# A change to a kernel

A Trainium2 kernel in raw Bass. Each change is traced through the code before it is run; then its result is given, and at the end why.

## The inputs

The reference program's inputs, by name, type and shape:

~~~text
x: float32 [8, 1024, 1024]
ctx_512: float32 [8, 64, 256]
L0_xattn_Wq: float32 [1024, 1024]
L0_xattn_Wkv_expand: float32 [2048, 256]
L0_xattn_Wout: float32 [1024, 1024]
L0_ffn_weight: bfloat16 [1024, 1024]
~~~

## The kernel

This version passes the check below. Parts that the changes do not touch are left out, as marked.

~~~python
from contextlib import ExitStack
import concourse.bass as bass
from concourse import mybir
F32 = mybir.dt.float32
F16 = mybir.dt.float16
BF16 = mybir.dt.bfloat16
U32 = mybir.dt.uint32
ALU = mybir.AluOpType
ACT = mybir.ActivationFunctionType
AX = mybir.AxisListType
ROWS_MAX = bass.bass_isa.ReduceOp.max
P = 128
HD = 64
LN_EPS = 1e-5
E4M3_MAX = 448.0
AMAX_TO = 2.0 ** 13
M_SCALE = 2.0 ** -20
N_SCALE = 2.0 ** -14
XN_SCALE = 2.0 ** 10
# ... lines 20 to 25 stand in the diff
MASKED = -3.0e38
def xattn_ffn_kernel(nc, x, ctx, Wq, Wkv, Wout, Wffn, out):
    B, S, H = x.shape
    SK, L = ctx.shape[1:]
    NH = H // HD
    NP = NH // 2
    CT = H // P
    LT = L // P
    TB = S // P
    T = B * TB
    KEYS = B * SK
    HALF = 512
# ... lines 38 to 40 left out
    with ExitStack() as scope:
        def sb(name, shape, dt):
            return scope.enter_context(nc.sbuf_tensor(name, shape, dt))
        def sem(name):
            return scope.enter_context(nc.semaphore(name))
        x1_dram = nc.dram_tensor("x1_scratch", [T * P, H], F32, kind="Internal").ap()
        kv_dram = nc.dram_tensor("kv_scratch", [2, P, 2 * NP, KEYS], F16, kind="Internal").ap()
        wq_stack = sb("wq_stack", [P, NH, H], F16)
        wo_t = sb("wo_t", [P, 2, NP, H], F16)
        m_buf = sb("m_buf", [P, 2, CT, H], F16)
        n_buf = sb("n_buf", [P, 2, NP, H], F16)
# ... lines 52 to 54 left out
        w8_raw = sb("w8_raw", [P, CT, H], BF16)
        tile_space = sb("tile_space", [P, 13, H], F32)
        xa = [tile_space[:, i, :] for i in (0, 1)]
        xr = [tile_space[:, i, :] for i in (2, 3)]
        xn = xa
        x1 = [tile_space[:, i, :] for i in (6, 7)]
        dev = xr
        sub = tile_space[:, 9, :]
# ... lines 63 to 69 left out
        xt_buf = [halves(i) for i in (5, 8)]
        pt_buf = [halves(i) for i in (10, 11)]
        xt_blocks = [blocks(i) for i in (5, 8)]
        pt_blocks = [blocks(i) for i in (10, 11)]
        ident = sb("ident", [P, P], F32)
        ident_bf = sb("ident_bf", [P, P], BF16)
# ... lines 76 to 81 left out
        from_f16 = sb("from_f16", [P, 4], F32)
        score_scale = sb("score_scale", [P, 1], F32)
        out_scale = sb("out_scale", [P, 1], F32)
        small = sb("small", [P, 16], F32)
        stats_a = sb("stats_a", [P, 2, 6], F32)
        stats_b = sb("stats_b", [P, 2, 6], F32)
        mv_a = [sb(f"mv_a{i}", [P, 2], F32) for i in (0, 1)]
        mv_b = sb("mv_b", [P, 2], F32)
        veps = [sb(f"veps_x{i}", [P, 1], F32) for i in (0, 1)]
# ... lines 91 to 96 stand in the diff
        mean1 = sb("mean1", [P, T], F32)
# ... lines 98 to 105 stand in the diff
        ps_x = scope.enter_context(nc.psum_tensor("ps_x", [P, H], F32))
        ps_p = scope.enter_context(nc.psum_tensor("ps_p", [P, H], F32))
        def flat(t):
            return t[:].rearrange("p a b c -> p (a b c)")
        wq_f = flat(m_buf).bitcast(F32).rearrange("p (j c) -> p j c", c=H)
        wout_f = flat(n_buf).bitcast(F32).rearrange("p (a c) -> p a c", c=H)
        wkv_f = tile_space[:, 8:12, :].rearrange("p a (b l) -> p (a b) l", l=L)
        ctx_f = tile_space[:, 12, :].rearrange("p (a l) -> p a l", l=L)
        wkv_t = tile_space[:, 4:8, :].rearrange("p (a q) r -> p a (q r)", a=LT)
# ... lines 115 to 154 left out
        got_xr = [sem("got_xr0"), sem("got_xr1")]
# ... lines 156 to 162 left out
        p_lo = sem("p_lo")
# ... lines 164 to 166 left out
        grow_free = [sem("grow_free0"), sem("grow_free1")]
        s_full = sem("s_full")
# ... lines 169 to 171 left out
        o_full = sem("o_full")
        x1_ready = sem("x1_ready")
        a_stats = sem("a_stats")
        a_aggr = sem("a_aggr")
        b_stats = sem("b_stats")
        b_aggr = sem("b_aggr")
# ... lines 178 to 181 left out
        kept = sem("kept")
        mean_ready = sem("mean_ready")
        dev_ready = sem("dev_ready")
        x1_done = sem("x1_done")
        x1_stored = [sem("x1_stored0"), sem("x1_stored1")]
# ... lines 187 to 198 stand in the diff
        quant_ready = sem("quant_ready")
        g_done = sem("g_done")
        a_done = sem("a_done")
        got_x1 = [sem(f"got_x1_{i}") for i in range(8)]
# ... lines 203 to 205 left out
        r_ready = sem("r_ready")
        r_full = sem("r_full")
        rt_ready = sem("rt_ready")
        y_full = sem("y_full")
# ... lines 210 to 218 stand in the diff
        x2 = [tile_space[:, i, :] for i in range(X2)]
        flat_n = flat(n_buf)
        v_t, u_t, g_t, a_t = ([flat_n[:, i * 2048:(i + 1) * 2048].bitcast(F32) for i in (k, k + 1)] for k in (0, 2, 4, 6))
        r_t = [tile_space[:, 10, :].bitcast(BF16)[:, i * H:(i + 1) * H] for i in (0, 1)]
        rt_t = [tile_space[:, 11, :].bitcast(BF16)[:, i * H:(i + 1) * H] for i in (0, 1)]
        y_t = [tile_space[:, 12, :].bitcast(BF16)[:, i * H:(i + 1) * H] for i in (0, 1)]
        r_ps = [ps_x[:, 0:HALF].bitcast(BF16), ps_p[:, 0:HALF].bitcast(BF16)]
        y_ps = [ps_s, ps_o]
        slots0 = [ps_s, ps_o, ps_x, ps_p]
        USES0 = 13
        def is_step(tt, n):
# ... lines 230 to 235 stand in the diff
        block = scope.enter_context(nc.Block())
        def batch(eng, b, step, unroll=False):
            step(b, 0, 0, b * TB)
            if unroll:
                for tt in range(1, 5):
                    step(b, tt, tt % 2, b * TB + tt)
            else:
                with eng.Fori(0, 2) as j:
                    step(b, 2 * j + 1, 1, b * TB + 2 * j + 1)
                    step(b, 2 * j + 2, 0, b * TB + 2 * j + 2)
            for tt in range(5, TB):
                step(b, tt, tt % 2, b * TB + tt)
        @block.sync
        def _(sp):
# ... lines 250 to 262 left out
            for i in range(2):
                half = slice(4 * i, 4 * i + 4)
                sp.dma_start(wout_f[:, half, :], wout_rows[:, half, :]).then_inc(got_wout[i], 16)
            def load_x(to, got, t, e):
                sp.dma_start(to[e], x_rows[bass.ds(t * P, P), :]).then_inc(got[e], 16)
# ... lines 268 to 311 left out
            sp.wait_ge(p_lo, 1)
            turn_p(0, 0)
            sp.dma_start(w8_raw[:], Wffn.rearrange("(a p) c -> p a c", p=P)).then_inc(got_w8, 16)
            def next_k(b):
                sp.wait_ge(grow_full[1], uses(b - 1, 0, CT - 1) + 1)
# ... lines 317 to 319 left out
            def next_v(b):
                sp.wait_ge(grow_full[1], uses(b - 1, 1, CT - 1) + 1)
                load_v(lambda s, rows: kv_dram[s, rows, NP:NG, bass.ds(b * SK, SK)])
            def step(b, tt, e, t):
                known = isinstance(t, int)
                if not (known and t == 0):
                    sp.wait_ge(x1_ready, t + 1)
                    sp.dma_start(x1_dram[bass.ds((t - 1) * P, P), :], x1[1 - e]).then_inc(x1_stored[1 - e], 16)
                if is_step(tt, 0) and not (known and t >= T - TB):
                    next_k(b + 1)
                if is_step(tt, 5) and not (known and t >= T - TB):
                    next_v(b + 1)
                if not known or t + 2 < T:
                    sp.wait_ge(x_lo, t + 3)
                    if not known or t + 4 < T:
                        load_x(xa, got_xa, t + 4, e)
                    turn_x(t + 2, e)
                if not known or t + 1 < T:
# ... lines 338 to 347 stand in the diff
                sp.dma_start(x2[i], x1_dram[bass.ds(t * P, P), :]).then_inc(got_x1[i], 16)
            for t in range(2):
                load_x1(t, t)
            for e in range(2):
                sp.wait_ge(x1_stored[e], 16 * (T // 2))
            sp.wait_ge(x1_done, T)
# ... lines 354 to 371 left out
        def _(pool):
            nc.gpsimd.memset(ident[:], 0.0).then_inc(const_made, 1)
# ... lines 374 to 381 left out
            nc.gpsimd.tensor_copy(ident_bf[:], ident[:]).then_inc(const_made, 1)
            nc.gpsimd.memset(flat(v_diag), 0.0).then_inc(diag_zeroed, 1)
            for i in range(2):
                pool.wait_ge(amax_rows, i + 1)
                nc.gpsimd.partition_all_reduce(amax4_all[:, i:i + 1], amax4[:, i:i + 1], P, ROWS_MAX).then_inc(amax_done, 1)
            def inverse_deviation(t, e):
                pool.wait_ge(var_ready, t + 1)
# ... lines 389 to 400 stand in the diff
            pool.wait_ge(var1_ready, 1)
# ... lines 402 to 409 stand in the diff
                    nc.gpsimd.tensor_tensor(x2[i], x2[i], y_t[i % 2], ALU.add).then_inc(sum_ready, 1)
        @block.tensor
        def _(pe):
            use = [0]
# ... lines 414 to 421 left out
            to = next_slot()
            for lt in range(LT):
                for a in range(KEYS // P):
                    mm = nc.tensor.transpose(to[:, (lt * 4 + a) * P:(lt * 4 + a + 1) * P],
                                             ctx_f[:, a, lt * P:(lt + 1) * P], ident[:])
            mm.then_inc(turned, 1)
            def turn_wkv(q):
                pe.wait_ge(got_wkv[q], 16)
                to = next_slot()
                for lt in range(LT):
                    for a in range(4):
                        mm = nc.tensor.transpose(to[:, (lt * 4 + a) * P:(lt * 4 + a + 1) * P],
                                                 wkv_f[:, 4 * q + a, lt * P:(lt + 1) * P], ident[:])
                mm.then_inc(turned, 1)
            def expand(g2):
                to = next_slot()
                for half in range(2):
                    g = 2 * g2 + half
                    for lt in range(LT):
                        mm = nc.tensor.matmul(to[:, half * HALF:(half + 1) * HALF],
                                              wkv_t[:, lt, g * P:(g + 1) * P], ctx_t[:, lt, :],
                                              start=(lt == 0), stop=(lt == LT - 1))
                mm.then_inc(turned, 1)
# ... lines 445 to 450 left out
            def make_m(ct, n):
                to = grow_ps[ct % 2]
                if not is_step(n, 0):
                    pe.wait_ge(grow_free[ct % 2], n)
                for h in range(NH):
                    cols = to[:, h * SK:(h + 1) * SK]
                    w = wq_stack[:, h, ct * P:(ct + 1) * P]
                    nc.tensor.matmul(cols, w, k_hilo[:, h, :], start=True, stop=False)
                    mm = nc.tensor.matmul(cols, w, k_lohi[:, h, :], start=False, stop=True)
                mm.then_inc(grow_full[ct % 2], 1)
            def make_n(j, n):
                to = grow_ps[j % 2]
                pe.wait_ge(grow_free[j % 2], n)
                for i, (vs, ws) in enumerate(PASSES):
                    for half in range(2):
                        cols = slice(half * HALF, (half + 1) * HALF)
# ... lines 467 to 474 stand in the diff
                            mm = nc.tensor.matmul(to[:, cols], left[:, ls, c * P:(c + 1) * P], right[:, rs, c, cols],
                                                  start=(c == 0 and i == 0),
                                                  stop=(c == CT - 1 and i == len(PASSES) - 1))
                    if c == CT - 1:
                        mm.then_inc(full, 1)
                    weave(c + 1)
            def turn(to, tile, full, by=ident):
                for c in range(CT):
                    mm = nc.tensor.transpose(to[:, c * P:(c + 1) * P], tile[:, c * P:(c + 1) * P], by[:])
                mm.then_inc(full, 1)
            def turn_w8(a):
# ... lines 486 to 492 stand in the diff
                n_here = is_step(tt, 0)
                if n_here:
# ... lines 495 to 526 stand in the diff
                to = (ps_s, ps_o)[j % 2]
                for a in range(CT):
                    mm = nc.tensor.transpose(to[:, a * P:(a + 1) * P], wout_f[:, a, j * P:(j + 1) * P], ident[:])
                mm.then_inc(wt_full, 1)
            pe.wait_ge(turned_read, USES0)
# ... lines 532 to 537 left out
            for c in range(CT):
                make_m(c, c // 2)
                if c == 1:
                    pe.wait_ge(wout_sum, CT)
                if c >= 1:
                    turn_wout(c)
            pe.wait_ge(wt_free, NP - 1)
            for k in range(2):
# ... lines 546 to 554 stand in the diff
                if not first:
                    pe.wait_ge(rt_ready, t - 1)
                turn(r_ps[e], r_t[e], r_full, ident_bf)
            def linear(t, e, first, between=lambda: None):
# ... lines 559 to 561 left out
                for c in range(CT):
                    for half in range(2):
                        cols = slice(half * HALF, (half + 1) * HALF)
                        mm = nc.tensor.matmul(y_ps[e][:, cols], rt_t[e][:, c * P:(c + 1) * P], w8_t[:, c, cols],
                                              start=(c == 0), stop=(c == CT - 1))
                    if c == CT // 2:
# ... lines 568 to 573 stand in the diff
            turn_r(2, 0, False)
            linear(1, 1, True)
            with pe.Fori(1, T // 2 - 1) as j:
                turn_r(2 * j + 1, 1, False)
# ... lines 578 to 584 left out
        def _(act):
            def copy_out(n, to):
                act.wait_ge(turned, n + 1)
                nc.scalar.activation(to, slots0[n % 4][:].rearrange("p (a k) -> p a k", a=2),
                                     ACT.Copy).then_inc(turned_read, 1)
            def split_wq_hi(i):
                pairs = slice(2 * i, 2 * i + 2)
                nc.scalar.activation(wq_nat_hi[:, pairs, :], wq_f[:, pairs, :], ACT.Copy,
                                     scale=to_f16[:, 0:1]).then_inc(wq_hi, 1)
# ... lines 594 to 610 left out
            for i in range(2):
                part = slice(4 * i, 4 * i + 4)
                nc.scalar.activation(k_hi_t[:, part, :], k_f[:, part, :], ACT.Copy, scale=to_f16[:, 1:2]).then_inc(k_hi, 1)
# ... lines 614 to 623 left out
            def take_n(c, n):
                act.wait_ge(grow_full[c % 2], n + 1)
                nc.scalar.activation(n_buf[:, 0, c, :], grow_ps[c % 2][:], ACT.Copy,
                                     scale=N_SCALE).then_inc(grow_hi[c % 2], 1)
            def take_m(c, n):
                act.wait_ge(grow_full[c % 2], n + 1)
                nc.scalar.activation(m_buf[:, 0, c, :], grow_ps[c % 2][:], ACT.Copy,
                                     scale=M_SCALE).then_inc(grow_hi[c % 2], 1)
            def x_high(t, e):
# ... lines 633 to 635 left out
                nc.scalar.activation(x_rows2[:, 0, :], xn[e], ACT.Copy, scale=XN_SCALE).then_inc(x_hi, 1)
            def p_high(t):
                act.wait_ge(p_ready, t + 1)
                if not is_step(t, 0):
                    act.wait_ge(p_turned, 16 * t)
                nc.scalar.activation(p_rows2[:, 0, :], pr, ACT.Copy, scale=P_SCALE).then_inc(p_hi, 1)
            def exponentials(t):
                act.wait_ge(s_read, t + 1)
                nc.scalar.activation(ex, sub, ACT.Exp, scale=score_scale[:]).then_inc(exp_done, 1)
# ... lines 645 to 656 stand in the diff
                                     ACT.Copy).then_inc(w8_read, 1)
            def step(b, tt, e, t):
                known = isinstance(t, int)
                last = known and t >= T - TB
                grow_n = lambda c: take_n(c, uses(b, 1, c))
                if is_step(tt, 0):
                    if known and t == 0:
                        act.wait_ge(kv_stored, 64)
                    for c in range(2):
                        grow_n(c)
                if not (known and t == 0):
                    deviations(t - 1, 1 - e)
# ... lines 669 to 676 stand in the diff
                    for c in range(4, CT):
                        grow_n(c)
                if last and tt >= 1:
                    copy_w8(tt - 1)
                if not known or t + 1 < T:
                    exponentials(t + 1)
                grow = is_step(tt, TB - 2) and not last
                grow_m = lambda c: take_m(c, uses(b + 1, 0, c))
                if grow:
                    grow_m(0)
# ... lines 687 to 692 stand in the diff
            def take_wout(j):
                act.wait_ge(wt_full, j + 1)
                nc.scalar.activation(wo_t[:, 0, j, :], (ps_s, ps_o)[j % 2][:], ACT.Copy,
                                     scale=to_f16[:, 2:3]).then_inc(wt_hi, 1)
            act.wait_ge(scales_made, 3)
            for c in range(CT):
# ... lines 699 to 701 left out
                take_wout(c)
                if c == 4:
                    x_high(0, 0)
            x_high(1, 1)
# ... lines 706 to 717 stand in the diff
                    act.wait_ge(g_done, t - 1)
                nc.scalar.activation(u_t[e], x2[i], ACT.Identity, bias=quant_b20[:, bass.ds(t, 1)],
                                     scale=quant_a20[:, bass.ds(t, 1)]).then_inc(u_ready, 1)
                if e == 0 and not is_step(t, 0):
                    if not first:
                        act.wait_ge(a_done, t - 1)
                    nc.scalar.activation(v_t[e], x2[i], ACT.Identity, bias=quant_b[:, bass.ds(t, 1)],
                                         scale=quant_a[:, bass.ds(t, 1)]).then_inc(v_ready, 1)
            def copy_rt(t, e, first):
# ... lines 727 to 729 left out
                nc.scalar.activation(rt_t[e], r_ps[e], ACT.Copy).then_inc(rt_ready, 1)
            def scaled(t, e, first):
# ... lines 732 to 734 left out
                nc.scalar.activation(y_t[e], y_ps[e][:], ACT.Copy, scale=small[:, 8:9]).then_inc(y_ready, 1)
# ... lines 736 to 756 left out
        def _(dve):
            steps = [0]
            def then(ins):
                steps[0] += 1
                ins.then_inc(dve_step, 1)
                dve.wait_ge(dve_step, steps[0])
            def powers(cols, n):
# ... lines 764 to 768 left out
                nc.vector.reciprocal(to_f16[:, cols], from_f16[:, cols]).then_inc(scales_made, 1)
                dve.wait_ge(scales_made, n)
            for i in range(4):
                dve.wait_ge(got_wq[i], 16)
                nc.vector.tensor_reduce(small[:, 4 + i:5 + i], wq_f[:, 2 * i:2 * i + 2, :], AX.XY, ALU.max,
                                        apply_absolute_value=True).then_inc(dve_step, 1)
            steps[0] = 4
            dve.wait_ge(dve_step, steps[0])
            nc.vector.tensor_reduce(amax4[:, 0:1], small[:, 4:8], AX.X, ALU.max).then_inc(amax_rows, 1)
# ... lines 778 to 812 left out
            def x_low(t, e):
                dve.wait_ge(x_hi, t + 1)
                nc.vector.scalar_tensor_tensor(out=x_rows2[:, 1, :], in0=xn[e], scalar=XN_SCALE, in1=x_rows2[:, 0, :],
                                               op0=ALU.mult, op1=ALU.subtract).then_inc(x_lo, 1)
            def p_low(t):
                dve.wait_ge(p_hi, t + 1)
                nc.vector.scalar_tensor_tensor(out=p_rows2[:, 1, :], in0=pr, scalar=P_SCALE, in1=p_rows2[:, 0, :],
                                               op0=ALU.mult, op1=ALU.subtract).then_inc(p_lo, 1)
            def variance(t, e):
                dve.wait_ge(got_xa[e], (t - e) * 8 + 16)
                for half in range(2):
                    nc.vector.bn_stats(stats_a[:, half, :], xa[e][:, half * HALF:(half + 1) * HALF]).then_inc(a_stats, 1)
                dve.wait_ge(a_stats, 2 * t + 2)
                nc.vector.memset(wait_carrier[:], 0.0)
                nc.vector.bn_aggr(mv_a[e][:], stats_a[:].rearrange("p a b -> p (a b)")).then_inc(a_aggr, 1)
                dve.wait_ge(a_aggr, t + 1)
                nc.vector.tensor_scalar(veps[e][:], mv_a[e][:, 1:2], LN_EPS, None, ALU.add).then_inc(var_ready, 1)
            def normalise(t, e):
                dve.wait_ge(rstd_ready, t + 1)
                nc.vector.tensor_scalar(xn[e], xa[e], mv_a[e][:, 0:1], rstd[e][:], ALU.subtract,
                                        ALU.mult).then_inc(xn_ready, 1)
# ... lines 834 to 837 left out
            def mask_scores(t):
                dve.wait_ge(s_full, t + 1)
                nc.vector.tensor_tensor(heads(ps_s[:]), heads(ps_s[:]),
                                        causal[:].unsqueeze(1).to_broadcast([P, NH, SK]), ALU.add).then_inc(masked, 1)
            def maxima(t, masks=None):
                if masks is None:
                    dve.wait_ge(s_full, t + 1)
                else:
                    dve.wait_ge(masked, masks)
                nc.vector.tensor_reduce(hmax[:], heads(ps_s[:]), AX.X, ALU.max).then_inc(max_done, 1)
                dve.wait_ge(max_done, t + 1)
                nc.vector.tensor_tensor(heads(sub), heads(ps_s[:]), across(hmax[:]), ALU.subtract).then_inc(s_read, 1)
            def sums(t):
                dve.wait_ge(exp_done, t + 1)
                nc.vector.tensor_reduce(hsum[:], heads(ex), AX.X, ALU.add).then_inc(sum_done, 1)
            def probabilities(t):
# ... lines 854 to 856 left out
                nc.vector.tensor_tensor(heads(pr), heads(ex), across(hinv[:]), ALU.mult).then_inc(p_ready, 1)
            def residual(t, e, stored=True):
                dve.wait_ge(o_full, t + 1)
                dve.wait_ge(got_xr[e], (t - e) * 8 + 16)
                if stored:
                    dve.wait_ge(x1_stored[e], (t - e) * 8)
                nc.vector.scalar_tensor_tensor(out=x1[e], in0=ps_o[:], scalar=out_scale[:], in1=xr[e], op0=ALU.mult,
                                               op1=ALU.add).then_inc(x1_ready, 1)
            def statistics(t, e):
                dve.wait_ge(x1_ready, t + 2)
                for half in range(2):
                    nc.vector.bn_stats(stats_b[:, half, :], x1[e][:, half * HALF:(half + 1) * HALF]).then_inc(b_stats, 1)
                dve.wait_ge(b_stats, 2 * t + 2)
                nc.vector.memset(wait_carrier[:], 0.0)
                nc.vector.bn_aggr(mv_b[:], stats_b[:].rearrange("p a b -> p (a b)")).then_inc(b_aggr, 1)
                dve.wait_ge(b_aggr, t + 1)
                nc.vector.tensor_scalar(neg_mean[e][:], mv_b[:, 0:1], -1.0, None, ALU.mult).then_inc(mean_ready, 1)
                nc.vector.tensor_copy(mean1[:, bass.ds(t, 1)], mv_b[:, 0:1]).then_inc(kept, 1)
                nc.vector.tensor_scalar(var1[:, bass.ds(t, 1)], mv_b[:, 1:2], LN_EPS, None, ALU.add).then_inc(kept, 1)
# ... lines 876 to 898 stand in the diff
                ahead = not known or t + 2 < T
                here = is_step(tt, 0)
                grow_n = lambda c: take_n(c, uses(b, 1, c))
                grow_m = lambda c: take_m(c, uses(b + 1, 0, c))
                if not (known and t == 0):
                    residual(t - 1, 1 - e, stored=not (known and t < 3))
# ... lines 905 to 914 left out
                if not (known and t == 0):
                    peak(t - 1, 1 - e)
                if ahead:
                    normalise(t + 2, e)
                if here:
                    grow_n(3)
                if ahead:
                    x_low(t + 2, e)
# ... lines 923 to 930 stand in the diff
                        maxima(t + 1, masks=b + 2)
                    else:
                        maxima(t + 1)
                    sums(t + 1)
                grow = is_step(tt, TB - 2) and not last
                if grow:
                    grow_m(0)
                if not known or t + 1 < T:
                    probabilities(t + 1)
                if grow:
                    grow_m(1)
                if not known or t + 1 < T:
                    p_low(t + 1)
# ... lines 944 to 963 stand in the diff
                                               in1=wo_t[:, 0, j, :], op0=ALU.mult, op1=ALU.subtract).then_inc(wt_free, 1)
            dve.wait_ge(wout_sum, CT)
            nc.vector.tensor_reduce(amax4[:, 2:3], wout_sums[:], AX.X, ALU.add).then_inc(amax_rows, 1)
            powers(slice(2, 4), 3)
            then(nc.vector.tensor_scalar(out_scale[:], from_f16[:, 2:3], from_f16[:, 3:4],
                                         1.0 / (N_SCALE * P_SCALE), ALU.mult, ALU.mult))
            for c in range(CT):
# ... lines 971 to 982 left out
            nc.vector.scalar_tensor_tensor(out=v_lo_t, in0=v_f, scalar=to_f16[:, 3:4], in1=v_hi_t, op0=ALU.mult,
                                           op1=ALU.subtract).then_inc(v_split, 1)
            dve.wait_ge(kv_stored, 32)
            mask_scores(0)
            maxima(0, masks=1)
            sums(0)
# ... lines 989 to 1008 stand in the diff
            then(nc.vector.scalar_tensor_tensor(out=quant_b[:], in0=mean1[:], scalar=-1.0, in1=quant_a[:], op0=ALU.mult,
                                                op1=ALU.mult))
            nc.vector.tensor_scalar(small[:, 8:9], small[:, 6:7], small[:, 4:5], None, ALU.mult).then_inc(dve_step, 1)
            nc.vector.tensor_scalar(quant_a20, quant_a[:], ROUND_SHIFT, None, ALU.mult).then_inc(dve_step, 1)
            steps[0] += 2
            dve.wait_ge(dve_step, steps[0])
            nc.vector.tensor_scalar(quant_b20, quant_b[:], ROUND_SHIFT, None, ALU.mult).then_inc(quant_ready, 1)
            def constant_g(t, e, first=False):
# ... lines 1017 to 1019 left out
                nc.vector.tensor_scalar(g_t[e].bitcast(U32), u_t[e].bitcast(U32), EXPONENT_BITS, HALF_BIT,
                                        ALU.bitwise_and, ALU.bitwise_or).then_inc(g_done, 1)
            def value_v(t, i, first=False):
# ... lines 1023 to 1025 left out
                nc.vector.tensor_scalar(v_t[1], x2[i], quant_a[:, bass.ds(t, 1)], quant_b[:, bass.ds(t, 1)], ALU.mult,
                                        ALU.add).then_inc(v_odd, 1)
            def rounded(t, e, first=False):
# ... lines 1029 to 1031 left out
                nc.vector.scalar_tensor_tensor(out=r_t[e], in0=g_t[e], scalar=ROUND_LEAST, in1=a_t[e], op0=ALU.max,
                                               op1=ALU.subtract).then_inc(r_ready, 1)
            def two_tiles(base, i, before, last=False):
# ... lines 1035 to 1038 left out
                nc.vector.scalar_tensor_tensor(out=a_t[0], in0=g_t[0], scalar=ROUND_LEAST, in1=v_t[0], op0=ALU.max,
                                               op1=ALU.add).then_inc(a_done, 1)
# ... lines 1041 to 1048 left out
                nc.vector.scalar_tensor_tensor(out=a_t[1], in0=g_t[1], scalar=ROUND_LEAST, in1=v_t[1], op0=ALU.max,
                                               op1=ALU.add).then_inc(a_done, 1)
# ... lines 1051 to 1054 left out
            nc.vector.tensor_scalar(v_t[0], x2[0], quant_a[:, 0:1], quant_b[:, 0:1], ALU.mult, ALU.add).then_inc(v_ready, 1)
# ... lines 1056 to 1082 left out
~~~

## The check

Each version is built for the chip and then run in the instruction-level simulator with its race detector on. The run must end, and the outputs must be finite and agree with the reference within bounds. A version can fail by a data race, a semaphore race, a deadlock, NaN or inf, wrong values, a read of memory that it has not written, or a refusal by the build. The simulator fills memory that was never written with NaN and refuses most reads of bytes that still belong to an earlier tile.

## Change 1, to the kernel above

~~~diff
--- before.py
+++ after.py
@@ -20,6 +20,7 @@
 P_SCALE = 2.0 ** 14
 AMAX_FLOOR = 2.0 ** -40
 ROUND_SHIFT = 2.0 ** 20
+ROUND_UNDER = 2.0 ** 20 - 4.0
 ROUND_LEAST = 1.5 * 2.0 ** 14
 EXPONENT_BITS = 0x7F800000
 HALF_BIT = 0x00400000
@@ -91,6 +92,7 @@
         rstd = [sb(f"rstd_x{i}", [P, 1], F32) for i in (0, 1)]
         neg_mean = [sb(f"neg_mean{i}", [P, 1], F32) for i in (0, 1)]
         wait_carrier = sb("wait_carrier", [P, 1], F32)
+        w_amax = sb("w_amax", [P, CT], F32)
         hmax = sb("hmax", [P, NH], F32)
         hsum = sb("hsum", [P, NH], F32)
         hinv = sb("hinv", [P, NH], F32)
@@ -98,8 +100,10 @@
         var1 = sb("var1", [P, T], F32)
         rstd1 = sb("rstd1", [P, T], F32)
         peak1 = sb("peak1", [P, T], F32)
-        quant_a = sb("quant_a", [P, T], F32)
-        quant_b = sb("quant_b", [P, T], F32)
+        quant_ab = sb("quant_ab", [P, 2 * T], F32)
+        quant_a, quant_b = quant_ab[:, 0:T], quant_ab[:, T:2 * T]
+        w_spread = quant_ab[:, 0:P]
+        spread = tile_space[:, 9, 0:P]
         quant_a20, quant_b20 = ident[:, 0:T], ident[:, T:2 * T]
         ps_s = scope.enter_context(nc.psum_tensor("ps_s", [P, H], F32))
         ps_o = scope.enter_context(nc.psum_tensor("ps_o", [P, H], F32))
@@ -187,12 +191,17 @@
         var1_ready = sem("var1_ready")
         rstd1_ready = sem("rstd1_ready")
         got_w8 = sem("got_w8")
+        w_amax_part = sem("w_amax_part")
         w_amax_rows = sem("w_amax_rows")
-        w_amax_done = sem("w_amax_done")
+        w_amax_turned = sem("w_amax_turned")
         w_scale_made = sem("w_scale_made")
         w_quot = sem("w_quot")
+        w_value = sem("w_value")
+        w_magnitude = sem("w_magnitude")
         x_amax_rows = sem("x_amax_rows")
-        x_amax_done = sem("x_amax_done")
+        x_amax_turned = sem("x_amax_turned")
+        o_half = sem("o_half")
+        end_step = sem("end_step")
         w8_ready = sem("w8_ready")
         w8_full = sem("w8_full")
         w8_read = sem("w8_read")
@@ -210,9 +219,6 @@
         y_ready = sem("y_ready")
         sum_ready = sem("sum_ready")
         out_stored = [sem(f"out_stored{i}") for i in range(8)]
-        wq_flat = wq_stack[:].rearrange("p h c -> p (h c)")
-        w_tmp = [wq_flat[:, i * 2048:(i + 1) * 2048].bitcast(F32) for i in range(4)]
-        w8_q = [wq_flat[:, 8192 + i * H:8192 + (i + 1) * H].bitcast(BF16) for i in range(2)]
         w8_t = wo_t[:, 0].bitcast(BF16)
         w8_ps = [ps_p[:, 0:HALF].bitcast(BF16), ps_x[:, 0:HALF].bitcast(BF16)]
         X2 = 8
@@ -230,6 +236,8 @@
             return isinstance(tt, int) and tt == n
         QUAD = CT // 2
         grow_ps = [ps_p, ps_x]
+        AMAX_AT = {(0, 5): (0, 1), (0, 7): (2, 3), (1, 5): (4, 5), (1, 7): (6, 7)}
+        QUANT_AT = {(3 + a // 2, 2 + a % 2 * 2): a for a in range(CT)}
         def uses(b, grown, c):
             return b * CT + grown * QUAD + c // 2
         PASSES = ((0, 0), (0, 1), (1, 0))
@@ -338,10 +346,8 @@
                     sp.wait_ge(p_lo, t + 2)
                     load_x(xr, got_xr, t + 1, 1 - e)
                     turn_p(t + 1, 1 - e)
-            batch(sp, 0, step)
-            with sp.Fori(1, B - 1) as b:
-                batch(sp, b, step)
-            batch(sp, B - 1, step, unroll=True)
+            for b in range(B):
+                batch(sp, b, step, unroll=(b == B - 1))
             sp.wait_ge(x1_ready, T + 1)
             sp.dma_start(x1_dram[(T - 1) * P:T * P, :], x1[(T - 1) % 2]).then_inc(x1_stored[(T - 1) % 2], 16)
             def load_x1(t, i):
@@ -389,12 +395,7 @@
                 nc.gpsimd.tensor_tensor(rstd[e][:], veps[e][:], minus_half[:, 0:1], ALU.pow).then_inc(rstd_ready, 1)
             pool.wait_ge(amax_rows, 3)
             nc.gpsimd.partition_all_reduce(amax4_all[:, 2:4], amax4[:, 2:4], P, ROWS_MAX).then_inc(amax_done, 1)
-            with pool.Fori(0, TB // 2) as j:
-                inverse_deviation(2 * j, 0)
-                inverse_deviation(2 * j + 1, 1)
-            pool.wait_ge(w_amax_rows, 1)
-            nc.gpsimd.partition_all_reduce(small[:, 1:2], small[:, 0:1], P, ROWS_MAX).then_inc(w_amax_done, 1)
-            with pool.Fori(TB // 2, T // 2) as j:
+            with pool.Fori(0, T // 2) as j:
                 inverse_deviation(2 * j, 0)
                 inverse_deviation(2 * j + 1, 1)
             old, new = slice(0, T - TB), slice(T - TB, T)
@@ -402,8 +403,6 @@
             nc.gpsimd.tensor_tensor(rstd1[:, old], var1[:, old], minus_half[:, old], ALU.pow).then_inc(rstd1_ready, 1)
             pool.wait_ge(var1_ready, 2)
             nc.gpsimd.tensor_tensor(rstd1[:, new], var1[:, new], minus_half[:, new], ALU.pow).then_inc(rstd1_ready, 1)
-            pool.wait_ge(x_amax_rows, 1)
-            nc.gpsimd.partition_all_reduce(small[:, 3:4], small[:, 2:3], P, ROWS_MAX).then_inc(x_amax_done, 1)
             with pool.Fori(0, T // X2) as q:
                 for i in range(X2):
                     pool.wait_ge(y_ready, q * X2 + i + 1)
@@ -467,8 +466,9 @@
                         mm = nc.tensor.matmul(to[:, cols], v_diag[:, vs, j, :], wo_t[:, ws, j, cols],
                                               start=(i == 0), stop=(i == len(PASSES) - 1))
                 mm.then_inc(grow_full[j % 2], 1)
-            def split_product(to, left, right, full, weave=lambda c: None):
+            def split_product(to, left, right, full, weave=lambda c: None, ready=lambda c: None):
                 for c in range(CT):
+                    ready(c)
                     for i, (ls, rs) in enumerate(PASSES):
                         for half in range(2):
                             cols = slice(half * HALF, (half + 1) * HALF)
@@ -486,7 +486,7 @@
                 pe.wait_ge(w8_ready, a + 1)
                 if a >= 2:
                     pe.wait_ge(w8_read, a - 1)
-                turn(w8_ps[a % 2], w8_q[a % 2], w8_full, ident_bf)
+                turn(w8_ps[a % 2], w8_raw[:, a, :], w8_full, ident_bf)
             def step(b, tt, e, t):
                 known = isinstance(t, int)
                 last = known and t >= T - TB
@@ -495,32 +495,46 @@
                     pe.wait_ge(got_v, 64 * b + 64)
                 if not known or t + 1 < T:
                     m_last = is_step(tt, TB - 1)
-                    if m_last:
-                        for k in range(2):
-                            pe.wait_ge(grow_free[k], uses(b + 1, 0, CT - 2) + (k == 0))
                     pe.wait_ge(x_turned, 16 * t + 32)
                     pe.wait_ge(s_read, t + 1)
                     def between(c):
                         if n_here and c < CT:
                             make_n(c, uses(b, 1, c))
-                        if m_last and c == CT - 1:
-                            pe.wait_ge(grow_free[1], uses(b + 1, 0, CT - 1) + 1)
+                    def m_chunk(c):
+                        if m_last:
+                            pe.wait_ge(grow_free[c % 2], uses(b + 1, 0, c) + 1)
                     between(0)
-                    split_product(ps_s, xt_buf[1 - e], m_buf, s_full, between)
+                    split_product(ps_s, xt_buf[1 - e], m_buf, s_full, between, m_chunk)
                 if last and tt >= 1:
                     turn_w8(tt - 1)
-                if n_here:
-                    for k in range(2):
-                        pe.wait_ge(grow_free[k], uses(b, 1, CT - 1) + 1)
+                if b == 2 and is_step(tt, 5):
+                    pe.wait_ge(w_amax_rows, 1)
+                    nc.tensor.transpose(ps_x[:, 0:P], w_spread, ident[:]).then_inc(w_amax_turned, 1)
                 pe.wait_ge(p_turned, 16 * t + 16)
                 pe.wait_ge(x1_ready, t + 1)
                 if is_step(tt, TB - 2) and not last:
                     pe.wait_ge(got_k, 128 * b + 256)
+                    if b == 2:
+                        pe.wait_ge(w_scale_made, 1)
+                    if b >= 3:
+                        pe.wait_ge(w8_ready, 2 * (b - 2))
                     def next_m(c):
                         make_m(c - 1, uses(b + 1, 0, c - 1))
                     split_product(ps_o, pt_buf[e], n_buf, o_full, next_m)
+                elif known and t == T - 1:
+                    for half in range(2):
+                        cols = slice(half * HALF, (half + 1) * HALF)
+                        for c in range(CT):
+                            for i, (ls, rs) in enumerate(PASSES):
+                                mm = nc.tensor.matmul(ps_o[:, cols], pt_buf[e][:, ls, c * P:(c + 1) * P],
+                                                      n_buf[:, rs, c, cols], start=(c == 0 and i == 0),
+                                                      stop=(c == CT - 1 and i == len(PASSES) - 1))
+                        mm.then_inc((o_half, o_full)[half], 1)
                 else:
-                    split_product(ps_o, pt_buf[e], n_buf, o_full)
+                    def n_chunk(c):
+                        if n_here:
+                            pe.wait_ge(grow_free[c % 2], uses(b, 1, c) + 1)
+                    split_product(ps_o, pt_buf[e], n_buf, o_full, ready=n_chunk)
             def turn_wout(j):
                 if j >= 2:
                     pe.wait_ge(wt_free, j - 1)
@@ -546,9 +560,8 @@
                 pe.wait_ge(grow_free[k], QUAD)
             pe.wait_ge(x_turned, 16)
             split_product(ps_s, xt_buf[0], m_buf, s_full)
-            with pe.Fori(0, B - 1) as b:
-                batch(pe, b, step)
-            batch(pe, B - 1, step, unroll=True)
+            for b in range(B):
+                batch(pe, b, step, unroll=(b == B - 1))
             turn_w8(CT - 1)
             def turn_r(t, e, first):
                 pe.wait_ge(r_ready, t + 1)
@@ -568,6 +581,8 @@
                         between()
                 mm.then_inc(y_full, 1)
             pe.wait_ge(w8_read, CT)
+            pe.wait_ge(x_amax_rows, 1)
+            nc.tensor.transpose(ps_x[:, 0:P], spread, ident[:]).then_inc(x_amax_turned, 1)
             pe.wait_ge(x1_ready, T + 1)
             turn_r(0, 0, True)
             linear(0, 0, True, lambda: turn_r(1, 1, True))
@@ -645,12 +660,16 @@
             def deviations(t, e):
                 act.wait_ge(mean_ready, t + 1)
                 nc.scalar.activation(dev[e], x1[e], ACT.Abs, bias=neg_mean[e][:]).then_inc(dev_ready, 1)
-            def quotients(a):
-                if a == 0:
-                    act.wait_ge(w_scale_made, 1)
-                else:
+            def quotients(a, t):
+                act.wait_ge(w_scale_made, 1)
+                act.wait_ge(p_lo, t + 1)
+                if a > 0:
                     act.wait_ge(w8_ready, a)
-                nc.scalar.activation(w_tmp[0], w8_raw[:, a, :], ACT.Copy, scale=small[:, 5:6]).then_inc(w_quot, 1)
+                nc.scalar.activation(sub, w8_raw[:, a, :], ACT.Copy, scale=small[:, 5:6]).then_inc(w_quot, 1)
+            def w_magnitudes(a, t):
+                act.wait_ge(w_value, a + 1)
+                act.wait_ge(p_lo, t + 2)
+                nc.scalar.activation(sub, ps_p[:], ACT.Abs, scale=ROUND_UNDER).then_inc(w_magnitude, 1)
             def copy_w8(a):
                 act.wait_ge(w8_full, a + 1)
                 nc.scalar.activation(w8_t[:, :, a * P:(a + 1) * P], w8_ps[a % 2].rearrange("p (c o) -> p c o", c=CT),
@@ -669,8 +688,9 @@
                 if is_step(tt, 0):
                     for c in range(2, 4):
                         grow_n(c)
-                if last:
-                    quotients(tt)
+                piece = QUANT_AT.get((b, tt))
+                if piece is not None:
+                    quotients(piece, t)
                 if not known or t + 2 < T:
                     x_high(t + 2, e)
                 if is_step(tt, 0):
@@ -687,6 +707,8 @@
                     grow_m(1)
                 if not known or t + 1 < T:
                     p_high(t + 1)
+                if piece is not None:
+                    w_magnitudes(piece, t)
                 if grow:
                     for c in range(2, CT):
                         grow_m(c)
@@ -706,12 +728,9 @@
             nc.scalar.activation(v_hi_t, v_f, ACT.Copy, scale=to_f16[:, 3:4]).then_inc(v_hi, 1)
             exponentials(0)
             p_high(0)
-            batch(act, 0, step)
-            with act.Fori(1, B - 1) as b:
-                batch(act, b, step)
-            batch(act, B - 1, step, unroll=True)
+            for b in range(B):
+                batch(act, b, step, unroll=True)
             copy_w8(CT - 1)
-            deviations(T - 1, 1)
             def values(t, i, e, first):
                 act.wait_ge(got_x1[i], (t - i) * (16 // X2) + 16)
                 if not first:
@@ -876,23 +895,19 @@
             def peak(t, e):
                 dve.wait_ge(dev_ready, t + 1)
                 nc.vector.tensor_reduce(peak1[:, bass.ds(t, 1)], dev[e], AX.X, ALU.max).then_inc(x1_done, 1)
-            def round_e4m3(rounded, v, u, g, s):
-                then(nc.vector.tensor_scalar(g.bitcast(U32), u.bitcast(U32), EXPONENT_BITS, HALF_BIT,
-                                             ALU.bitwise_and, ALU.bitwise_or))
-                then(nc.vector.scalar_tensor_tensor(out=s, in0=g, scalar=ROUND_LEAST, in1=v, op0=ALU.max, op1=ALU.add))
-                return nc.vector.scalar_tensor_tensor(out=rounded, in0=g, scalar=ROUND_LEAST, in1=s, op0=ALU.max,
-                                                      op1=ALU.subtract)
-            def quantise_w8(a):
+            def w_values(a):
                 SPLIT16 = 2.0 ** 8 + 1.0
-                w, s, v, u = w_tmp
                 dve.wait_ge(w_quot, a + 1)
-                then(nc.vector.scalar_tensor_tensor(out=s, in0=w, scalar=SPLIT16, in1=w, op0=ALU.mult, op1=ALU.subtract))
-                then(nc.vector.scalar_tensor_tensor(out=v, in0=w, scalar=SPLIT16, in1=s, op0=ALU.mult, op1=ALU.subtract))
-                then(nc.vector.tensor_scalar(u, v, ROUND_SHIFT, None, ALU.mult))
-                if a >= 2:
-                    dve.wait_ge(w8_full, a - 1)
-                round_e4m3(w8_q[a % 2], v, u, w, s).then_inc(w8_ready, 1)
-                dve.wait_ge(w8_ready, a + 1)
+                then(nc.vector.scalar_tensor_tensor(out=ps_x[:], in0=sub, scalar=SPLIT16, in1=sub, op0=ALU.mult,
+                                                    op1=ALU.subtract))
+                nc.vector.scalar_tensor_tensor(out=ps_p[:], in0=sub, scalar=SPLIT16, in1=ps_x[:], op0=ALU.mult,
+                                               op1=ALU.subtract).then_inc(w_value, 1)
+            def w_rounded(a):
+                dve.wait_ge(w_magnitude, a + 1)
+                then(nc.vector.scalar_tensor_tensor(out=ps_x[:], in0=sub, scalar=ROUND_LEAST, in1=ps_p[:],
+                                                    op0=ALU.max, op1=ALU.add))
+                nc.vector.scalar_tensor_tensor(out=w8_raw[:, a, :], in0=sub, scalar=ROUND_LEAST, in1=ps_x[:],
+                                               op0=ALU.max, op1=ALU.subtract).then_inc(w8_ready, 1)
             def step(b, tt, e, t):
                 known = isinstance(t, int)
                 last = known and t >= T - TB
@@ -923,8 +938,9 @@
                 if here:
                     for c in range(4, CT):
                         grow_n(c)
-                if last and tt < TB - 1:
-                    quantise_w8(tt)
+                piece = QUANT_AT.get((b, tt))
+                if piece is not None:
+                    w_values(piece)
                 if not known or t + 1 < T:
                     if is_step(tt, TB - 1):
                         mask_scores(t + 1)
@@ -944,20 +960,25 @@
                 if grow:
                     for c in range(2, CT):
                         grow_m(c)
-                if known and t == 3:
+                if piece is not None:
+                    w_rounded(piece)
+                for a in AMAX_AT.get((b, tt), ()):
                     dve.wait_ge(got_w8, 16)
-                    nc.vector.tensor_reduce(small[:, 0:1], w8_raw[:], AX.XY, ALU.max,
-                                            apply_absolute_value=True).then_inc(w_amax_rows, 1)
-                if known and t == 6:
-                    dve.wait_ge(w_amax_done, 1)
+                    nc.vector.tensor_reduce(w_amax[:, a:a + 1], w8_raw[:, a, :], AX.X, ALU.max,
+                                            apply_absolute_value=True).then_inc(w_amax_part, 1)
+                if (b, tt) == (2, 0):
+                    dve.wait_ge(w_amax_part, CT)
+                    then(nc.vector.tensor_reduce(small[:, 0:1], w_amax[:], AX.X, ALU.max))
+                    nc.vector.tensor_copy(w_spread, small[:, 0:1].to_broadcast([P, P])).then_inc(w_amax_rows, 1)
+                if (b, tt) == (2, 5):
+                    dve.wait_ge(w_amax_turned, 1)
+                    then(nc.vector.tensor_reduce(small[:, 1:2], ps_x[:, 0:P], AX.X, ALU.max))
                     then(nc.vector.tensor_scalar(small[:, 4:5], small[:, 1:2], 1.0 / E4M3_MAX, 1e-12, ALU.mult, ALU.max))
                     nc.vector.reciprocal(small[:, 5:6], small[:, 4:5]).then_inc(w_scale_made, 1)
                 if last:
                     if tt == 1:
                         dve.wait_ge(kept, 2 * (T - TB))
                         nc.vector.tensor_copy(small[:, 15:16], mv_b[:, 0:1]).then_inc(var1_ready, 1)
-                    if tt == TB - 1:
-                        quantise_w8(tt)
             def take_wout(j):
                 dve.wait_ge(wt_hi, j + 1)
                 nc.vector.scalar_tensor_tensor(out=wo_t[:, 1, j, :], in0=(ps_s, ps_o)[j % 2][:], scalar=to_f16[:, 2:3],
@@ -989,20 +1010,44 @@
             probabilities(0)
             p_low(0)
             nc.vector.memset(wait_carrier[:], 0.0).then_inc(x1_ready, 1)
-            batch(dve, 0, step, unroll=True)
-            with dve.Fori(1, B - 1) as b:
-                batch(dve, b, step)
-            batch(dve, B - 1, step, unroll=True)
-            residual(T - 1, 1)
-            statistics(T - 1, 1)
-            dve.wait_ge(kept, 2 * T)
-            nc.vector.tensor_copy(small[:, 15:16], mv_b[:, 0:1]).then_inc(var1_ready, 1)
-            peak(T - 1, 1)
+            for b in range(B):
+                batch(dve, b, step, unroll=True)
+            edge = small[:, 8:12]
+            dve.wait_ge(got_xr[1], (T - 2) * 8 + 16)
+            dve.wait_ge(x1_stored[1], (T - 2) * 8)
+            for half in range(2):
+                cols = slice(half * HALF, (half + 1) * HALF)
+                dve.wait_ge((o_half, o_full)[half], (1, T)[half])
+                nc.vector.scalar_tensor_tensor(out=x1[1][:, cols], in0=ps_o[:, cols], scalar=out_scale[:],
+                                               in1=xr[1][:, cols], op0=ALU.mult,
+                                               op1=ALU.add).then_inc((end_step, x1_ready)[half], 1)
+                dve.wait_ge((end_step, x1_ready)[half], (1, T + 1)[half])
+                nc.vector.bn_stats(stats_b[:, half, :], x1[1][:, cols]).then_inc(b_stats, 1)
+                for k, what in enumerate((ALU.max, ALU.min)):
+                    nc.vector.tensor_reduce(edge[:, 2 * k + half:2 * k + half + 1], x1[1][:, cols], AX.X,
+                                            what).then_inc(end_step, 1)
+            dve.wait_ge(b_stats, 2 * T)
+            nc.vector.memset(wait_carrier[:], 0.0)
+            nc.vector.bn_aggr(mv_b[:], stats_b[:].rearrange("p a b -> p (a b)")).then_inc(b_aggr, 1)
+            dve.wait_ge(b_aggr, T)
+            nc.vector.tensor_scalar(var1[:, T - 1:T], mv_b[:, 1:2], LN_EPS, None, ALU.add).then_inc(var1_ready, 1)
+            nc.vector.tensor_copy(mean1[:, T - 1:T], mv_b[:, 0:1]).then_inc(kept, 1)
+            dve.wait_ge(end_step, 5)
+            nc.vector.tensor_tensor(edge[:, 0:1], edge[:, 0:1], edge[:, 1:2], ALU.max).then_inc(end_step, 1)
+            nc.vector.tensor_tensor(edge[:, 2:3], edge[:, 2:3], edge[:, 3:4], ALU.min).then_inc(end_step, 1)
+            dve.wait_ge(end_step, 7)
+            nc.vector.tensor_tensor(edge[:, 0:1], edge[:, 0:1], mv_b[:, 0:1], ALU.subtract).then_inc(end_step, 1)
+            nc.vector.tensor_tensor(edge[:, 2:3], mv_b[:, 0:1], edge[:, 2:3], ALU.subtract).then_inc(end_step, 1)
+            dve.wait_ge(end_step, 9)
+            nc.vector.tensor_tensor(peak1[:, T - 1:T], edge[:, 0:1], edge[:, 2:3], ALU.max).then_inc(x1_done, 1)
             dve.wait_ge(rstd1_ready, 2)
             dve.wait_ge(x1_done, T)
-            then(nc.vector.tensor_tensor(quant_a20, peak1[:], rstd1[:], ALU.mult))
-            nc.vector.tensor_reduce(small[:, 2:3], quant_a20, AX.X, ALU.max).then_inc(x_amax_rows, 1)
-            dve.wait_ge(x_amax_done, 1)
+            then(nc.vector.tensor_tensor(quant_a[:], peak1[:], rstd1[:], ALU.mult))
+            then(nc.vector.tensor_reduce(small[:, 2:3], quant_a[:], AX.X, ALU.max))
+            nc.vector.tensor_copy(spread, small[:, 2:3].to_broadcast([P, P])).then_inc(x_amax_rows, 1)
+            dve.wait_ge(x_amax_turned, 1)
+            then(nc.vector.tensor_reduce(small[:, 3:4], ps_x[:, 0:P], AX.X, ALU.max))
+            dve.wait_ge(kept, 2 * T - 1)
             then(nc.vector.tensor_scalar(small[:, 6:7], small[:, 3:4], 1.0 / E4M3_MAX, 1e-12, ALU.mult, ALU.max))
             then(nc.vector.reciprocal(small[:, 7:8], small[:, 6:7]))
             then(nc.vector.tensor_scalar(quant_a[:], rstd1[:], small[:, 7:8], None, ALU.mult))
~~~

### Trace

1. Hunks in order.
   - `ROUND_UNDER` = 2^20 − 4 is new.
   - `w_amax` [P, CT] is new. `quant_ab` [P, 2T] replaces two tiles; `w_spread` aliases its first P columns, and `spread` aliases part of tile 9 (`sub`).
   - Semaphores: all-reduce ones go; `w_amax_part`, `w_amax_turned`, `w_value`, `w_magnitude`, `x_amax_turned`, `o_half`, `end_step` arrive.
   - The scratch in `wq_stack` goes. `AMAX_AT` and `QUANT_AT` schedule pieces.
   - SP and PE: Python loop over b. ACT and DVE: fully unrolled.
   - Pool: two all-reduces go and the loops merge.
   - PE: per-chunk waits, two transposes into `ps_x`, a half-by-half last product.
   - ACT and DVE: W8 quantisation through `sub`, `ps_x`, `ps_p`; a new final tile.

2. Sizes. `KEYS // P` is used as 4 and `NH * SK` fills H=1024 with NH=16, so SK=64, KEYS=512, B=8. `turn_w8(tt - 1)` plus `turn_w8(CT - 1)` must give 8 pieces, so TB=8. Then T=64 and 2T=128=P, and `w_spread` fills `quant_ab` exactly. Space grows by 32 bytes per partition.

3. Python b with a `Fori` inside for SP and PE: does `b == 2 and is_step(tt, 5)` see an integer? `batch` passes tt=5..7 from a Python range, so yes. `QUANT_AT` and `AMAX_AT` are looked up on ACT and DVE only, where `unroll=True`. `then` counts in Python, and no DVE loop around the new calls breaks that count.

4. W8 maximum. `AMAX_AT` yields 8 increments of `w_amax_part` over b=0,1 after `got_w8`; (2,0) waits for CT=8. `then` guards `small[:, 0:1]`, and the broadcast copy raises `w_amax_rows`. At (2,5) PE transposes into `ps_x[:, 0:P]`: row i then holds all 128 row maxima, so the reduce gives the full maximum everywhere. Is `ps_x` free? At (2,0) `n_chunk` waits `uses(b, 1, c) + 1` for every c, so both grow buffers have been emptied. The next PE writer, `make_m` at tt=6, comes after `pe.wait_ge(w_scale_made, 1)`, which DVE raises after its read. `ident` is still intact, because `quant_a20` is written only at the end.

5. Chunked waits. For `m_last` at b=0, c=0 needs `grow_free[0]` ≥ 9 and c=7 needs `grow_free[1]` ≥ 12. Four M and four N uses per parity precede, so these values mark exactly that chunk's release. `split_product` at c reads only `right[:, rs, c, cols]`. The N wait works alike: b=0 gives 5 to 8. No chunk is read ahead of its wait.

6. Quantising piece 0 at (3,2), t=26. ACT writes `sub` after its own `exponentials(26)` and after `p_lo` ≥ 27. DVE reads it after `w_quot` ≥ 1, writes `ps_x`, then `ps_p`, then overwrites `sub` in `maxima(27)`, behind its wait on `max_done`, which a DVE instruction issued after those reads raises. ACT reads `sub` in `exponentials(27)`, then does `p_high(27)`. `w_magnitudes` waits `w_value` ≥ 1 and `p_lo` ≥ 28. DVE issues `p_low(27)` before `w_rounded`, so there is no cycle. `w_rounded` waits `w_magnitude`, and the next writer of `sub` is DVE itself in step 27.

7. Could PE touch `ps_x` or `ps_p` meanwhile? `make_n` ran at tt=0, and its readers finish before DVE reaches tt=2, since DVE takes the last `grow_n`. `make_m` at tt=6 follows `w8_ready` ≥ 2·(b−2): 2 at b=3, 8 at b=6, equal to the pieces done by then. ACT reads `ps_p` only between `w_value` and `w_magnitude`, while DVE touches other PSUM. Each new DVE instruction has one PSUM input, as the Trainium skill's PSUM page demands, and its PSUM outputs are fp32.

8. Rounding without the exponent mask. For v in [2^e, 2^(e+1)), |v|·(2^20−4) lies in about [2^(e+20), 2^(e+21)), where the fp32 spacing is 2^(e−3), the E4M3 step. Is a tie rounded to even? At v=(k+½)·2^(e−3), 4v is 4k+2 spacings, an even count, and v·2^20 is even too, so parity survives. At v=2^e the product falls just below the binade, where the spacing is finer and 2^e is still exact. At the top, adding v/2^20 relative is less than the 2^-18 taken off, so no crossing occurs. Below 2^-6 `ROUND_LEAST` sets a step of 2^-9. The sign is reversed by `max - s`, as in the removed routine and in `rounded` for x. Values hold.

9. `w8_raw` in place: `quotients(a)` reads row block a before `w_rounded(a)` writes it, and the amax reads precede `w_scale_made`. `turn_w8` waits `w8_ready` ≥ a+1, long satisfied in b=7.

10. Last tile. PE raises `o_half` after columns 0–511 and `o_full` (64) after the rest. `ps_o` is two banks, so DVE reads bank 0 while PE writes bank 1. `end_step` goes 1, then 3, 5, 7, 9, each waited at 1, 5, 7, 9 with nothing else able to meet them early. `x1_ready` reaches 65. `x1_stored[1]` ≥ 496 is 31 stores, which tiles 1 to 61 supply. `got_xr[1]` ≥ 512 is 32 loads. max(max−mean, mean−min) equals the largest absolute deviation.

11. `kept`: 63 `statistics` calls give 126, plus one for `mean1`, 127 = 2T−1. But `var1_ready` reaches 2 with no wait on `kept`, where the old code waited `2 * T`. Does Pool read `var1[:, 62]` unordered? That write precedes the `bn_aggr` whose `b_aggr` ≥ 64 DVE waits for before issuing the last `var1` write. The skill gives VectorE as strict FIFO, and the printed SP wait on `p_lo` likewise covers the earlier `peak` read of `dev`. So the write is behind the increment, unless the detector treats each completion separately.

12. Ending. `quant_a` serves as scratch, leaving `ident` for the transpose of `spread`. Tile 9's last readers are `p_high(63)`, waited by `p_low`, and DVE itself. PE waits `w8_read` 8 and `x_amax_rows`; `turn_r` into `ps_x` needs `r_ready`, which comes after DVE's read. `quant_a20` overwrites `ident` after `x_amax_turned`. `small[:, 8:9]` is rewritten after the edge reads. Removing `deviations(T - 1, 1)` leaves no wait at `mean_ready` or `dev_ready` = T.

13. Weighing. No step ended in a fault. The riskiest new access is Pool's read of `var1[:, new]`, closed by `dve.wait_ge(b_aggr, T)` ahead of the `var1_ready` increment on an in-order queue. If that were not accepted, the failure would be a data race. The forecast is a pass.

Verdict before the run: it passes the check (chance of passing: 83 in 100).

### Result

The version passed the check. It also gave the right result on a Trainium2 chip.

## Why change 1 passed

A near version failed with a data race:

~~~text
PsumBankConflict: PSUM bank conflict (core 0): PE WRITE(ps_x) and the earlier Activation READ(ps_x) both use PSUM bank 4, partitions 0-31, and nothing orders them: the earlier instruction is Activation instruction #443 and engine PE is only synchronized with Activation instructions through #441.
Prior Instruction I-10680 : ACT Activation wait:S[w8_full]>=8 out=[dt.bfloat16@wo_t_set+896:[[16384, 128], [1024, 8], [1, 128]]] in=[dt.bfloat16@ps_x_set:[[2048, 128], [1, 1024]], 0, 1, 0] func=ActivationFunctionType.Copy  update:S[w8_read]++1
[cut]
~~~

From that version to this one:

~~~diff
--- before.py
+++ after.py
@@ -581,7 +581,7 @@
                         between()
                 mm.then_inc(y_full, 1)
+            pe.wait_ge(w8_read, CT)
             pe.wait_ge(x_amax_rows, 1)
             nc.tensor.transpose(ps_x[:, 0:P], spread, ident[:]).then_inc(x_amax_turned, 1)
-            pe.wait_ge(w8_read, CT)
             pe.wait_ge(x1_ready, T + 1)
             turn_r(0, 0, True)
~~~

The riskiest place is the second new transpose, `nc.tensor.transpose(ps_x[:, 0:P], spread, ident[:])`. `w8_ps` puts piece 7 in `ps_x`, and ACT's `copy_w8(CT - 1)` reads it right after the last batch. The printed `pe.wait_ge(w8_read, CT)`, ahead of the new transpose, keeps it right: `w8_read` reaches 8 only when that copy completes.

`x_amax_rows` cannot replace that wait. DVE raises it after waits on `x1_done`, `rstd1_ready` and its own steps. The change removes ACT's `deviations(T - 1, 1)`, issued after `copy_w8(CT - 1)`, so DVE no longer waits for ACT that late. `turn_w8(7)` waits for `w8_read` 6 only.

The near version put the wait below the transpose. Its message names the pair of engines: a PE write to `ps_x` against the ACT read with `wait:S[w8_full]>=8` and `update:S[w8_read]++1`, instruction #443. That is the copy of piece 7. PE was synchronised with ACT through #441. The PE instruction has no printed id, but moving the wait removes the conflict, so it is likely the `spread` transpose.

The rule is in the message and in the Trainium skill's PSUM page: engines sharing a bank and quadrant need an ordering. The page lists a TensorE write against a ScalarE read as a collision. The near version on a chip: not run.

The trace in hindsight. The forecast was right. Step 12 holds the deciding line, "PE waits `w8_read` 8", but does not say that ACT's copy of piece 7 reads `ps_x`. Step 13 names the `var1` read as riskiest instead of this access.

Step 5, "reads only `right[:, rs, c, cols]`": `split_product` also reads `left[:, ls, c * P:(c + 1) * P]`.

Step 7, "each new DVE instruction has one PSUM input": some have none, such as the reduction of `w8_raw`; the limit is at most one. Also "ACT reads `ps_p` only between `w_value` and `w_magnitude`": `copy_w8`, `take_m` and `take_n` read it too, at other times.

The detector's pass settles step 11's doubt for the simulator: the `var1` order was accepted.

To carry over. When a new PE write reuses a PSUM bank at a phase change, find the last engine that still reads that bank and check that a wait that covers that read stands before the write. A removed late instruction may have carried that order before.
